# A change to a kernel

A Trainium2 kernel in raw Bass. Each change is traced through the code before it is run; then its result is given, and at the end why.

## The inputs

From the reference program:

~~~python
kernel_name = 'mk_xattn_ffn_d2_seqx_r4_4f4fe9'
~~~

The reference program's inputs, by name, type and shape:

~~~text
x: float32 [16, 256, 256]
ctx_1024: float32 [16, 256, 256]
L0_xattn_Wk: float32 [256, 256]
L0_xattn_Wv: float32 [256, 256]
L0_xattn_bv: float32 [256]
L0_xattn_Wq: float32 [256, 256]
L0_xattn_bq: float32 [256]
L0_xattn_Wo: float32 [256, 256]
L0_xattn_bo: float32 [256]
L0_ffn_ln_g: float32 [256]
L0_ffn_ln_b: float32 [256]
L0_ffn_wq: float32 [256, 256]
L0_ffn_wk: float32 [256, 256]
L0_ffn_wv: float32 [256, 256]
L0_ffn_wo: float32 [256, 256]
L0_ffn_gate_w: float32 [8, 256]
L0_ffn_w1: float32 [8, 256, 1024]
L0_ffn_b1: float32 [8, 1024]
L0_ffn_w2: float32 [8, 1024, 256]
L0_ffn_b2: float32 [8, 256]
L1_xattn_Wq: float32 [256, 256]
L1_xattn_bq: float32 [256]
L1_xattn_Wk: float32 [256, 256]
L1_xattn_bk: float32 [256]
L1_xattn_Wv: float32 [256, 256]
L1_xattn_bv: float32 [256]
L1_ffn_wq: float32 [256, 256]
L1_ffn_bq: float32 [256]
L1_ffn_wk: float32 [256, 256]
L1_ffn_bk: float32 [256]
L1_ffn_wv: float32 [256, 256]
L1_ffn_bv: float32 [256]
L1_ffn_wo: float32 [256, 256]
L1_ffn_bo: float32 [256]
L1_ffn_ln1_g: float32 [256]
L1_ffn_ln1_b: float32 [256]
L1_ffn_ln2_g: float32 [256]
L1_ffn_ln2_b: float32 [256]
L1_ffn_wr: float32 [256, 8]
L1_ffn_w1: float32 [8, 256, 1024]
L1_ffn_b1: float32 [8, 1024]
L1_ffn_w2: float32 [8, 1024, 256]
L1_ffn_b2: float32 [8, 256]
~~~

## The kernel

This version passes the check below. Parts that the changes do not touch are left out, as marked.

~~~python
from contextlib import ExitStack
from itertools import product as product_of
import concourse.bass as bass
from concourse import mybir
F32 = mybir.dt.float32
F32R = mybir.dt.float32r
I32 = mybir.dt.int32
ALU = mybir.AluOpType
ACT = mybir.ActivationFunctionType
AX = mybir.AxisListType.X
P = 128
EPS = 1e-5
SLOT = 32
PARTS = 3
MROW = PARTS * SLOT
C_MASK = {8: 0, 16: 4}
C_SEL, C_HALF, C_EPS, C_FIRST, C_BASE, C_TRI, C_IDENT, C_PAST, C_ID, C_ALL = 8, 12, 16, 20, 28, 36, 164, 292, 296, 328
ROW = 256 + 4
def now(eng, value):
    eng.compute_val(value)
    return value
def wait_first(eng, static, sem, value):
    value = now(eng, value)
    eng.wait_ge(*static)
    eng.wait_ge(sem, value)
class Events:
    def __init__(self, sem, names):
        self.sem, self.names, self.done = sem, names.split(), []
    def start(self, eng):
        eng.sem_inc(self.sem, 1)
    def before(self, rnd):
        return rnd * len(self.names) + 1
    def at(self, rnd, name):
        return rnd * len(self.names) + self.names.index(name) + 2
    def tick(self, name):
        assert self.names[len(self.done) % len(self.names)] == name, (self.names, self.done, name)
        self.done.append(name)
        return self.sem, 1
class Heads:
    def __init__(self, name, width, D, sem):
        self.width = width
        self.nh = SLOT // width
        self.slots = D // SLOT
# ... lines 44 to 57 left out
        self.os = sem(f"{name}_os")
def chain(*threads):
    for thread in threads:
        yield from thread
def steps(thread, n):
    for _ in range(n):
        next(thread)
def weave(main, side, n_main, n_side, tail):
    done = 0
    for i in range(n_main):
        next(main)
        while done < n_side and done * (n_main - tail) < (i + 1) * n_side:
            next(side)
            done += 1
    steps(side, n_side - done)
def idle(n):
    return iter([0] * n)
LIN1, LIN2, POST, HEADS_B, HEADS_D = 12, 18, 5, 26, 13
def schedule(fori, n, lin1, lin2, post, heads_b, heads_d, masks_b, masks_d):
    def round_(r, b=True, p=True, l=True, d=True, ahead=True, last=False):
        nxt = lin1(r + 1) if ahead else iter(())
        side = post(r - 2, last) if p else iter(())
        steps(side, 3 if p else 0)
        if b:
            masks_b(r)
        side = chain(side, lin2(r - 1, ahead) if l else iter(()), (next(nxt) for _ in range(2 * ahead)))
        weave(heads_b(r) if b else iter(()), side, HEADS_B * b, (POST - 3) * p + LIN2 * l + 2 * ahead, TAIL_B)
        steps(nxt, 2 * ahead)
        if d:
            masks_d(r - 1)
        weave(heads_d(r - 1) if d else iter(()), nxt, HEADS_D * d, (LIN1 - 4) * ahead, TAIL_D)
    round_(-1, b=False, p=False, l=False, d=False)
    round_(0, p=False, l=False, d=False)
    round_(1, p=False)
    with fori(2, n - 1) as r:
        round_(r)
    round_(n - 1, ahead=False)
    round_(n, b=False, ahead=False, last=True)
    round_(n + 1, b=False, l=False, d=False, ahead=False, last=True)
TAIL_B, TAIL_D = 5, 3
def layers(nc, a, out, scratch, sem, ident, ones, cst, logits, bank):
    B, S, D = a["x"].shape
    NE, _, FD = a["L0_ffn_w1"].shape
    DC, FC = D // P, FD // P
    assert S == 2 * P and DC == 2 and FC == 8 and B % NE == 0
    x_d = a["x"].rearrange("b (t p) d -> b p t d", p=P)
    ctx_d = a["ctx_1024"].rearrange("b (t p) d -> b p t d", p=P)
    res_d = out[0:B * S, :].rearrange("(b t p) d -> b p t d", p=P, t=2)
    tok_d = scratch["tokens"].rearrange("(b t p) d -> b p t d", p=P, t=2)
    w1_d = a["L0_ffn_w1"].rearrange("e (c p) f -> e p c f", p=P)
    w2_d = a["L0_ffn_w2"].rearrange("e (f p) d -> e p f d", p=P)
    with ExitStack() as stack:
        def sb(name, shape, dt=F32):
            return stack.enter_context(nc.sbuf_tensor(name, shape, dt))
        def tile(name, dt=F32):
            return sb(name, [P, 2, D], dt)
        MA, WA, MC, WvC = tile("MA"), tile("WA"), tile("MC"), tile("WvC")
        wB = {n: tile(f"wB_{n}") for n in ("wq", "wk", "wv", "wo")}
        wD = {n: tile(f"wD_{n}") for n in ("wq", "wk", "wv", "wo")}
        wr = sb("wr", [P, DC, NE])
        cols, b1T = sb("cols", [P, 24]), sb("b1T", [P, B, FC])
        rowA, rowbvC, rowu, rowbvD, rowboD, rowg2, rowb2 = (
# ... lines 120 to 126 left out
        AO = {8: tile("AO0"), 16: tile("AO1")}
        zT, prT, AOTD, H2T, XP, YD = pT, AOT, pT, XFT, XF, X2
        QH, QL, KH, KL = (t[:, :, :].bitcast(F32R) for t in (PR, cT, tile("KH"), AOT))
        diag = sb("diag", [P, 2, P])
        bn, mv = sb("bn", [P, 2, 6]), sb("mv", [P, 2, 2])
        uw, rr = sb("uw", [P, 4]), sb("rr", [P, 4])
        st = sb("st", [P, 20])
        W1, W2, B2 = sb("W1", [P, DC, FD]), sb("W2", [P, FC, D]), sb("B2", [P, 1, D])
        HT = sb("HT", [P, FC, 2 * P])
        KS = HT[:, :, :].rearrange("p (c g) t -> p c g t", c=DC)
        KSs = HT
        QS = {8: sb("QS0", [P, 8, D], F32R), 16: sb("QS1", [P, 8, D], F32R)}
        KM = {8: sb("KM0", [P, 8, 4, D], F32R), 16: sb("KM1", [P, 8, 2, D], F32R)}
        MX, MH, MT = sb("MX", [P, 2, 2, 4]), sb("MH", [P, 2, 2, 4], F32R), sb("MT", [P, 2, 2, P])
        PT = sb("PT", [P, 8, 2, D])
        VA = {w: sb(f"VA{w}", [P, 2, D // w * (w + 1) + SLOT - w - 1]) for w in (8, 16)}
        OS = sb("OS", [P, 8, D])
        rh = sb("rh", [P, 4, 4, 4])
        raw = {n: PT[:, i, :, :] for i, n in enumerate(("WqA", "WkA", "WvA", "WoA", "WqC", "WkC"))}
        vecs, b1rows = OS[0:24, 0, 0:P], OS[:, 1, 0:P]
        def halves(b):
            return bank[b][:, :].rearrange("p (c t) -> p c t", c=2)
        def row(t):
            return t[:, :, :].broadcast_to([P, 2, D])
        COLS = ["L0_xattn_bv", "L0_xattn_bq", "L0_ffn_ln_g", "L0_ffn_ln_b", "L1_xattn_bq", "L1_xattn_bk",
                "L1_ffn_bq", "L1_ffn_bk", "L1_ffn_ln1_g", "L1_ffn_ln1_b",
                "L1_ffn_ln2_g", "L1_ffn_ln2_b"]
        NV = 2 * len(COLS)
        def col(name, c):
            i = 2 * COLS.index(name) + c
            return cols[:, i:i + 1]
        s_load, s_zero, s_cst, s_setpe, s_set = (sem(n) for n in ("s_load", "s_zero", "s_cst", "s_setpe", "s_set"))
        s_x, s_cxA, s_cxC, s_w, s_store = (sem(n) for n in ("s_x", "s_cxA", "s_cxC", "s_w", "s_store"))
        s_stack = {(s, w): sem(f"s_stack_{w}{s}") for s in "BD" for w in "kq"}
        STACKED = 16 * PARTS * 4
        h0, h1 = Heads("h0", 8, D, sem), Heads("h1", 16, D, sem)
        pe = {"A": Events(sem("pe_A"), "nT cxT qT s pT cT o"),
              "B1": Events(sem("pe_B1"), "nT k q v"), "HB": Events(sem("pe_HB"), "os0 os1 os2 os3"),
              "B2": Events(sem("pe_B2"), "aoT wo xfT f0 f1 f2 f3 y"),
              "C": Events(sem("pe_C"), "nT cxT qT self s pT cT o"),
              "D1": Events(sem("pe_D1"), "nT k q v"), "HD": Events(sem("pe_HD"), "os0 os1"),
              "D2": Events(sem("pe_D2"), "aoT wo nT lg")}
        dve = {"A": Events(sem("dve_A"), "bn mv uw n cxT max nb pT rs x"),
               "B1": Events(sem("dve_B1"), "bn mv uw y n kl ql v"), "HB": Events(sem("dve_HB"), "rh0 os0 rh1 os1 rh2 os2 rh3 os3"),
               "B2": Events(sem("dve_B2"), "aoT xf xfT x"),
               "C": Events(sem("dve_C"), "bn mv uw n cxT c0 c max mxs mxc nb z rs diag pT x"),
               "D1": Events(sem("dve_D1"), "bn mv uw y n kl ql v"), "HD": Events(sem("dve_HD"), "rh0 os0 rh1 os1"),
               "D2": Events(sem("dve_D2"), "aoT xp bn mv uw n h2T lg")}
        pool = {"A": Events(sem("pool_A"), "r xb"), "B1": Events(sem("pool_B1"), "r"), "HB": Events(sem("pool_HB"), "x1 y"),
                "B2": Events(sem("pool_B2"), "xb"), "C": Events(sem("pool_C"), "r xb prT"), "D1": Events(sem("pool_D1"), "r yb"),
                "D2": Events(sem("pool_D2"), "r g h2 res")}
        act = {"A": Events(sem("act_A"), "nT qT exp cT"), "B1": Events(sem("act_B1"), "zT kh qh mask0 mask1"),
               "B2": Events(sem("act_B2"), "f0 f1 f2 f3"), "C": Events(sem("act_C"), "nT qT exp pn cT"),
               "D1": Events(sem("act_D1"), "zT kh qh mask0 mask1")}
        def wait(eng, table, part, rnd, name):
            eng.wait_ge(table[part].sem, table[part].at(rnd, name))
        block = stack.enter_context(nc.Block())
        rows = lambda n: a[n].rearrange("(c p) d -> p c d", p=P)
        loads = [(raw[n], rows(f"L0_xattn_{n[:2]}" if n[2] == "A" else f"L1_xattn_{n[:2]}")) for n in raw]
        loads += [(WvC[:, :, :], rows("L1_xattn_Wv"))]
        loads += [(w[n][:, :, :], rows(f"{layer}_ffn_{n}")) for w, layer in ((wB, "L0"), (wD, "L1")) for n in w]
# ... lines 188 to 194 left out
        NLOAD = 16 * len(loads)
        NSET = 11
        @block.sync
        def _(sp):
            def load_x(b):
                sp.dma_start(X0[:, :, :], x_d[b]).then_inc(s_x, 16)
            def load_cx(b, s):
                sp.dma_start(CX[:, :, :], ctx_d[b]).then_inc(s, 16)
            def load_w(b):
                e = now(sp, b % NE)
                sp.dma_start(W1[:, :, :], w1_d[e]).then_inc(s_w, 16)
                sp.dma_start(W2[:, :, :], w2_d[e]).then_inc(s_w, 16)
                sp.dma_start(B2[:, 0, :], a["L0_ffn_b2"][e].partition_broadcast(P)).then_inc(s_w, 16)
            def ready(table, part, rnd, name):
                value = now(sp, table[part].at(rnd, name))
                sp.wait_ge(s_cst, 1)
                sp.wait_ge(table[part].sem, value)
            load_x(0)
            load_cx(0, s_cxA)
            for dst, src in loads:
                sp.dma_start(dst, src).then_inc(s_load, 16)
            load_w(0)
            sp.wait_ge(s_cst, 1)
            slots_d = scratch["slots"].rearrange("(n p r) d -> n p (r d)", p=P, r=4)
            zeros = HT[:, :, :].rearrange("p f t -> p (f t)")
            for i in range(slots_d.shape[0]):
                sp.dma_start(slots_d[i], zeros[:, 0:4 * ROW]).then_inc(s_zero, 16)
            sp.wait_ge(s_zero, 16 * slots_d.shape[0])
            sp.sem_inc(s_store, 16)
            def stacks(part, s, width, b):
                for w, name, parts, heads_, rests_ in (("k", "kl", (0, 0, 1), KH, KL), ("q", "ql", (0, 1, 0), QH, QL)):
                    now(sp, b)
                    ready(dve, part, b, name)
                    dst = KS if w == "k" else QS[width][:, :, :].rearrange("p (c g) t -> p c g t", c=DC)
                    for k, rest in enumerate(parts):
                        for g in range(4):
                            src = (rests_ if rest else heads_)[g * SLOT:(g + 1) * SLOT, :, :].bitcast(F32)
                            sp.dma_start(dst[k * SLOT:(k + 1) * SLOT, :, g, :].bitcast(F32), src).then_inc(s_stack[s, w], 16)
            def lin1(b):
                first = isinstance(b, int) and b == 0
                yield from idle(6)
                if not first:
                    ready(pe, "A", b, "cT")
                    load_cx(now(sp, b - 1), s_cxC)
                else:
                    ready(pe, "A", b, "cT")
                    load_cx(1, s_cxA)
                    ready(dve, "A", b, "n")
                    ready(pool, "A", b, "xb")
                    load_x(1)
                yield
                yield from idle(3)
                stacks("B1", "B", 8, b)
                yield
                yield
            def lin2(b, more):
                yield from idle(6)
                if not (isinstance(b, int) and b == B - 1):
                    nb = now(sp, b + 1)
                    ready(pe, "B2", b, "y")
                    ready(pool, "B2", b, "xb")
                    load_w(nb)
                yield
                yield from idle(5)
                ready(pe, "C", b, "cT")
                if more:
                    nb = now(sp, b + 2)
                    load_cx(nb, s_cxA)
                    load_x(nb)
                elif b == B - 2:
                    load_cx(B - 1, s_cxC)
                yield
                yield from idle(3)
                stacks("D1", "D", 16, b)
                yield
                yield
            def post(b, last):
                yield from idle(2)
                ready(pool, "D2", b, "h2")
                sp.dma_start(tok_d[now(sp, b)], H2[:, :, :]).then_inc(s_store, 16)
                ready(pool, "D2", b, "res")
                sp.dma_start(res_d[now(sp, b)], RES[:, :, :]).then_inc(s_store, 16)
                yield
                yield from idle(2)
            schedule(sp.Fori, B, lin1, lin2, post, lambda b: idle(HEADS_B), lambda b: idle(HEADS_D), lambda b: None, lambda b: None)
            sp.wait_ge(s_store, 16 + B * 32)
        @block.gpsimd
        def _(g):
            def ready(sem_, value):
                wait_first(g, (s_cst, 1), sem_, value)
            g.memset(HT[:, :, :], 0.0).then_inc(s_cst, 1)
            g.memset(MT[:, :, :, :], 0.0)
            for w in VA:
                g.memset(VA[w][:, :, :], 0.0)
                g.memset(QS[w][:, :, :].bitcast(F32), 0.0)
                g.memset(KM[w][:, :, :, :].bitcast(F32), 0.0)
            g.memset(ones[:, :], 1.0).then_inc(s_cst, 1)
            def power(part, b):
                ready(dve[part].sem, dve[part].at(b, "uw"))
                g.tensor_tensor(rr[:, :], uw[:, :], cst[:, C_HALF:C_HALF + 4], ALU.pow).then_inc(*pool[part].tick("r"))
            g.wait_ge(s_load, NLOAD)
            g.wait_ge(s_set, NSET)
            for events in pool.values():
                events.start(g)
            def lin1(b):
                power("A", b)
                yield
                ready(dve["A"].sem, dve["A"].at(b, "n"))
                g.tensor_tensor(XB[:, :, :], X0[:, :, :], row(rowA), ALU.add).then_inc(*pool["A"].tick("xb"))
                yield
                yield from idle(5)
                power("B1", b)
                yield
                yield from idle(4)
            def heads_b(b):
                yield from idle(HEADS_B - 1)
                if not (isinstance(b, int) and b == 0):
                    ready(dve["B2"].sem, dve["B2"].at(b - 1, "x"))
                ready(dve["B1"].sem, dve["B1"].at(b, "n"))
                g.tensor_copy(X1c[:, :, :], X1[:, :, :]).then_inc(*pool["HB"].tick("x1"))
                g.tensor_copy(Yc[:, :, :], Y[:, :, :]).then_inc(*pool["HB"].tick("y"))
                yield
            def lin2(b, more):
                yield from idle(3)
                ready(s_w, b * 48 + 48)
                ready(pool["HB"].sem, pool["HB"].at(b, "x1"))
                ready(pool["D2"].sem, pool["D2"].before(b))
                g.tensor_tensor(XB[:, :, :], X1c[:, :, :], row(B2), ALU.add).then_inc(*pool["B2"].tick("xb"))
                yield
                yield from idle(2)
                power("C", b)
                yield
                ready(dve["C"].sem, dve["C"].at(b, "n"))
                g.tensor_tensor(XB[:, :, :], X2[:, :, :], row(rowbvC), ALU.add).then_inc(*pool["C"].tick("xb"))
                yield
                yield
                ready(act["C"].sem, act["C"].at(b, "qT"))
                g.tensor_tensor(prT[:, :, :], qT[:, :, :], nT[:, :, :], ALU.mult).then_inc(*pool["C"].tick("prT"))
                yield
                yield from idle(3)
                power("D1", b)
                yield
                ready(dve["D1"].sem, dve["D1"].at(b, "y"))
                g.tensor_tensor(YB[:, :, :], YD[:, :, :], row(rowboD), ALU.add).then_inc(*pool["D1"].tick("yb"))
                yield
                yield from idle(3)
            def post(b, last):
                yield
                power("D2", b)
                yield
                ready(s_store, 16 + b * 32)
                ready(dve["D2"].sem, dve["D2"].at(b, "n"))
                g.tensor_tensor(XB[:, :, :], N[:, :, :], row(rowg2), ALU.mult).then_inc(*pool["D2"].tick("g"))
                ready(pool["D2"].sem, pool["D2"].at(b, "g"))
                g.tensor_tensor(H2[:, :, :], XB[:, :, :], row(rowb2), ALU.add).then_inc(*pool["D2"].tick("h2"))
                g.tensor_tensor(RES[:, :, :], X3[:, :, :], XP[:, :, :], ALU.add).then_inc(*pool["D2"].tick("res"))
                yield
                yield from idle(2)
            schedule(g.Fori, B, lin1, lin2, post, heads_b, lambda b: idle(HEADS_D), lambda b: None, lambda b: None)
        @block.tensor
        def _(t):
            mm = t.matmul
            t.wait_ge(s_load, NLOAD)
            t.wait_ge(s_cst, 2)
            def turn(b, src):
                for c in range(2):
                    for r in range(2):
                        i = t.transpose(halves(b)[:, c, r * P:(r + 1) * P], src[:, r, c * P:(c + 1) * P], ident)
                return i
            def product(b, lhsT, rhs, m=2, last=True):
                for o in range(m):
                    for c in range(2):
                        i = mm(halves(b)[:, o, :], lhsT[:, c, o * P:(o + 1) * P], rhs[:, c, :], start=c == 0, stop=last and c == 1)
                return i
# ... lines 369 to 387 left out
                i = mm(bank[2][:, 0:D], col("L0_xattn_bv", c).broadcast_to([P, P]), nT[:, c, :], start=c == 0, stop=c == 1)
            i.then_inc(s_setpe, 1)
            for c in range(2):
                i = mm(bank[3][:, 0:D], col("L1_xattn_bk", c).broadcast_to([P, P]), qT[:, c, :], start=c == 0, stop=c == 1)
            i.then_inc(s_setpe, 1)
            t.wait_ge(s_set, NSET)
            for events in pe.values():
                events.start(t)
            def heads(part, before, s, h, b):
                V, K, Q, per = VA[h.width], KM[h.width], QS[h.width], h.width + 1
                base = {n: now(t, b * v) for n, v in dict(scored=h.slots * h.units, head=h.heads, slot=h.slots, group=h.groups).items()}
                for i, p in product_of(range(h.slots + 3), range(h.pairs)):
                    if (i, p) == (0, 0):
                        wait(t, act, before, b, "mask0")
                        t.wait_ge(s_stack[s, "q"], b * STACKED + STACKED)
                    if (i, p) == (h.slots // 2, 0):
                        wait(t, act, before, b, "mask1")
                    if i < h.slots:
                        for u in range(2 * p, 2 * p + 2):
                            r, pair = divmod(u, h.pairs)
                            n = i * h.units + u
                            if n >= 2:
                                t.wait_ge(h.maxed, base["scored"] + (n - 1))
                            mm(halves(n % 2), Q[0:MROW, i, r * P:(r + 1) * P], K[0:MROW, i, 2 * pair:2 * pair + 2, :], start=True, stop=True).then_inc(h.scored, 1)
                    if 1 <= i <= h.slots and p == 0:
                        t.wait_ge(h.parted, base["slot"] + i)
                        if i >= 2:
                            t.wait_ge(h.rows, base["slot"] + (i - 1))
                        for r in range(2):
                            x = t.transpose(bank[5][:, r * P:(r + 1) * P], MT[:, (i - 1) % 2, r, :], ident)
                        x.then_inc(h.turned, 1)
                    if 2 <= i <= h.slots + 1:
                        slot = i - 2
                        if p == 0:
                            t.wait_ge(h.rows, base["slot"] + (slot + 1))
                        for j in range(2 * p, 2 * p + 2):
# ... lines 424 to 426 left out
                            for kc in range(2):
                                x = mm(halves(2 + n % 2)[:, kc, :], K[:, slot, j, kc * P:(kc + 1) * P], Q[:, slot, :], start=True, stop=True)
                            x.then_inc(h.st, 1)
                    if i >= 3 and p == h.pairs - 1 and (i - 2) * h.nh % 4 == 0:
# ... lines 431 to 453 left out
            def lin1(b):
                yield from idle(2)
                if isinstance(b, int) and b < 2:
                    if b:
                        wait(t, dve, "B1", 0, "v")
                else:
                    wait(t, dve, "D1", b - 2, "v")
                E = pe["A"]
                wait(t, dve, "A", b, "n")
                turn(6, N).then_inc(*E.tick("nT"))
                t.wait_ge(s_cxA, b * 16 + 16)
                turn(7, CX).then_inc(*E.tick("cxT"))
                yield
                wait(t, act, "A", b, "nT")
                product(6, MA, nT).then_inc(*E.tick("qT"))
                yield
                wait(t, act, "A", b, "qT")
                wait(t, dve, "A", b, "cxT")
                product(7, qT, cxT).then_inc(*E.tick("s"))
                yield
                wait(t, act, "A", b, "exp")
                turn(6, PR).then_inc(*E.tick("pT"))
                yield
                wait(t, dve, "A", b, "pT")
                product(7, CX, pT).then_inc(*E.tick("cT"))
                yield
                wait(t, act, "A", b, "cT")
                product(6, cT, WA).then_inc(*E.tick("o"))
                yield
                yield
                E = pe["B1"]
                wait(t, dve, "B1", b, "n")
                turn(7, N).then_inc(*E.tick("nT"))
                yield
                wait(t, act, "B1", b, "zT")
                product(7, wB["wk"], zT).then_inc(*E.tick("k"))
                product(6, wB["wq"], zT).then_inc(*E.tick("q"))
                yield
                wait(t, dve, "B1", b, "ql")
                product(6, zT, wB["wv"]).then_inc(*E.tick("v"))
                yield
            def lin2(b, more):
                E = pe["B2"]
                if isinstance(b, int) and b == 0:
                    wait(t, dve, "B1", 1, "v")
                else:
                    wait(t, dve, "D2", b - 1, "lg")
# ... lines 501 to 510 left out
                for k in range(4):
                    if k >= 2:
                        wait(t, act, "B2", b, f"f{k - 2}")
                    product(7 - k % 2, W1[:, :, 2 * k * P:], XFT).then_inc(*E.tick(f"f{k}"))
                    if k % 2:
                        yield
                wait(t, act, "B2", b, "f3")
                for r in range(2):
                    for f in range(FC):
# ... lines 520 to 525 left out
                E = pe["C"]
# ... lines 527 to 530 left out
                yield
                wait(t, act, "C", b, "nT")
                product(6, MC, nT).then_inc(*E.tick("qT"))
                yield
# ... lines 535 to 541 left out
                yield
                wait(t, act, "C", b, "pn")
                turn(7, PR).then_inc(*E.tick("pT"))
                yield
# ... lines 546 to 552 left out
                yield
                wait(t, act, "C", b, "cT")
                product(7, cT, WvC).then_inc(*E.tick("o"))
                yield
                yield
                E = pe["D1"]
                wait(t, dve, "D1", b, "n")
                turn(6, N).then_inc(*E.tick("nT"))
                yield
                wait(t, act, "D1", b, "zT")
                product(6, wD["wk"], zT).then_inc(*E.tick("k"))
                product(7, wD["wq"], zT).then_inc(*E.tick("q"))
                yield
                wait(t, dve, "D1", b, "ql")
                product(7, zT, wD["wv"]).then_inc(*E.tick("v"))
                yield
            def post(b, last):
                E = pe["D2"]
                if last:
                    wait(t, dve, "D1", b, "v")
                else:
                    wait(t, dve, "B1", b + 2, "v")
                turn(6, AO[16]).then_inc(*E.tick("aoT"))
                yield
                wait(t, dve, "D2", b, "aoT")
                product(7, AOTD, wD["wo"]).then_inc(*E.tick("wo"))
                yield
                yield
                wait(t, dve, "D2", b, "n")
                turn(6, N).then_inc(*E.tick("nT"))
                yield
                wait(t, dve, "D2", b, "h2T")
                for r in range(2):
                    for c in range(2):
                        x = mm(bank[7][:, r * NE:(r + 1) * NE], H2T[:, c, r * P:(r + 1) * P], wr[:, c, :], start=c == 0, stop=c == 1)
                x.then_inc(*E.tick("lg"))
                yield
            schedule(t.Fori, B, lin1, lin2, post, lambda b: heads("HB", "B1", "B", h0, b), lambda b: heads("HD", "D1", "D", h1, b), lambda b: None, lambda b: None)
        @block.vector
        def _(v):
# ... lines 593 to 602 left out
            for n, (dst, b) in enumerate(((nT, 2), (qT, 3), (cxT, 4))):
                v.wait_ge(s_setpe, 2 + n)
                v.tensor_copy(dst[:, :, :], halves(b)).then_inc(s_set, 1)
            for n, (dst, b) in enumerate(((MA, 5), (WA, 6), (MC, 7))):
                v.wait_ge(s_setpe, 5 + n)
                v.tensor_copy(dst[:, :, :], halves(b)).then_inc(s_set, 1)
            v.wait_ge(s_setpe, 8)
            v.tensor_copy(qkbias[:, :], bank[0][:, NV:NV + 4]).then_inc(s_set, 1)
# ... lines 611 to 619 left out
            def moments(part, X, b):
                E = dve[part]
                for r in range(2):
                    x = v.bn_stats(bn[:, r, :], X[:, r, :])
                x.then_inc(*E.tick("bn"))
                wait_first(v, (s_cst, 2), E.sem, E.at(b, "bn"))
                for r in range(2):
                    x = v.bn_aggr(mv[:, r, :], bn[:, r, :])
                x.then_inc(*E.tick("mv"))
                wait(v, dve, part, b, "mv")
                v.tensor_scalar(uw[:, 0:2], mv[:, :, 1], EPS, None, ALU.add)
                v.tensor_scalar(uw[:, 2:4], mv[:, :, 1], 1.0 + EPS, EPS * EPS, ALU.mult, ALU.add).then_inc(*E.tick("uw"))
            def norm(dst, X, k):
                for r in range(2):
                    x = v.tensor_scalar(dst[:, r, :], X[:, r, :], mv[:, r, 0:1], rr[:, k + r:k + r + 1], ALU.subtract, ALU.mult)
                return x
            def take(part, bnk, dst, b, name):
                wait(v, pe, part, b, name)
                v.tensor_copy(dst[:, :, :], halves(bnk)).then_inc(*dve[part].tick(name))
            def rests(part, b, qbank, kbank, bias):
                for n, bnk, head, rest, name in (("k", kbank, KH, KL, "L1_ffn_bk"), ("q", qbank, QH, QL, "L1_ffn_bq")):
                    wait(v, act, part, b, n + "h")
                    if bias:
                        for c in range(2):
                            x = v.scalar_tensor_tensor(rest[:, c, :], halves(bnk)[:, c, :], col(name, c), head[:, c, :].bitcast(F32), ALU.add, ALU.subtract)
                    else:
                        x = v.tensor_tensor(rest, halves(bnk), head.bitcast(F32), ALU.subtract)
                    x.then_inc(*dve[part].tick(n + "l"))
            def values(part, b, w, bnk, bias):
                wait(v, pe, part, b, "v")
                for r in range(2):
                    dst = VA[w][:, r, 0:D // w * (w + 1)].rearrange("p (h d) -> p h d", d=w + 1)[:, :, 0:w]
                    src = halves(bnk)[:, r, :].rearrange("p (h d) -> p h d", d=w)
                    if bias:
                        x = v.tensor_tensor(dst, src, rowbvD[:, 0, :].rearrange("p (h d) -> p h d", d=w), ALU.add)
                    else:
                        x = v.tensor_copy(dst, src)
                x.then_inc(*dve[part].tick("v"))
            def heads(part, h, b):
                E, Q = dve[part], QS[h.width]
# ... lines 660 to 681 left out
                for q in range(h.groups // 2):
                    half, r = divmod(q, 2)
                    ps = bank[q % 2][:, :].rearrange("p (g j d) -> p g j d", g=4, j=4)
                    wait(v, pe, part, b, f"os{q}")
                    v.reciprocal(rh[:, q, :, :], ps[:, :, :, h.width]).then_inc(*E.tick(f"rh{q}"))
                    wait(v, dve, part, b, f"rh{q}")
                    v.tensor_tensor(AO[h.width][:, r, half * per:(half + 1) * per].rearrange("p (g j d) -> p g j d", g=4, j=4), ps[:, :, :, 0:h.width],
                                    rh[:, q, :, :].unsqueeze(3).broadcast_to([P, 4, 4, h.width]), ALU.mult).then_inc(*E.tick(f"os{q}"))
                    yield
            def lin1(b):
                E = dve["A"]
                v.wait_ge(s_x, b * 16 + 16)
                moments("A", X0, b)
                yield
                wait(v, pool, "A", b, "r")
                norm(N, X0, 0).then_inc(*E.tick("n"))
                yield
                take("A", 7, cxT, b, "cxT")
                yield
                yield
                wait(v, pe, "A", b, "s")
                v.tensor_reduce(st[:, 0:2], halves(7), AX, ALU.max).then_inc(*E.tick("max"))
                wait(v, dve, "A", b, "max")
                v.tensor_scalar(st[:, 2:4], st[:, 0:2], -float(D) ** -0.5, None, ALU.mult).then_inc(*E.tick("nb"))
                yield
                take("A", 6, pT, b, "pT")
                v.reciprocal(st[:, 6:8], st[:, 4:6]).then_inc(*E.tick("rs"))
                yield
                yield
                v.wait_ge(pool["HB"].sem, pool["HB"].before(b))
                wait(v, pe, "A", b, "o")
                wait(v, pool, "A", b, "xb")
                wait(v, dve, "A", b, "rs")
                for r in range(2):
                    x = v.scalar_tensor_tensor(X1[:, r, :], halves(6)[:, r, :], st[:, 6 + r:7 + r], XB[:, r, :], ALU.mult, ALU.add)
                x.then_inc(*E.tick("x"))
                wait(v, dve, "A", b, "x")
                moments("B1", X1, b)
                yield
                E = dve["B1"]
                wait(v, pool, "B1", b, "r")
                norm(Y, X1, 0).then_inc(*E.tick("y"))
                norm(N, X1, 2).then_inc(*E.tick("n"))
                yield
                yield
                rests("B1", b, 6, 7, False)
                yield
                values("B1", b, 8, 6, False)
                yield
            def lin2(b, more):
                E = dve["B2"]
# ... lines 733 to 748 left out
                E = dve["C"]
# ... lines 750 to 770 left out
                yield
                wait(v, act, "C", b, "pn")
                v.tensor_tensor(st[:, 14:16], st[:, 4:6], st[:, 8:10], ALU.add).then_inc(*E.tick("z"))
                wait(v, dve, "C", b, "z")
# ... lines 775 to 790 left out
                E = dve["D1"]
                wait(v, pool, "D1", b, "r")
                norm(YD, X3, 0).then_inc(*E.tick("y"))
                norm(N, X3, 2).then_inc(*E.tick("n"))
# ... lines 795 to 800 left out
            def post(b, last):
                E = dve["D2"]
                take("D2", 6, AOTD, b, "aoT")
                yield
                wait(v, pe, "D2", b, "wo")
                wait(v, pool, "D1", b, "yb")
                v.tensor_tensor(XP[:, :, :], halves(7), YB[:, :, :], ALU.add).then_inc(*E.tick("xp"))
                wait(v, dve, "D2", b, "xp")
                moments("D2", XP, b)
                yield
                wait(v, pool, "D2", b, "r")
                norm(N, XP, 0).then_inc(*E.tick("n"))
                yield
                wait(v, pe, "D2", b, "nT")
                for c in range(2):
                    x = v.tensor_scalar(H2T[:, c, :], halves(6)[:, c, :], col("L1_ffn_ln2_g", c), col("L1_ffn_ln2_b", c), ALU.mult, ALU.add)
                x.then_inc(*E.tick("h2T"))
                yield
                wait(v, pe, "D2", b, "lg")
                v.tensor_copy(logits[:, bass.ts(b, 2), :], bank[7][:, 0:2 * NE].rearrange("p (t e) -> p t e", t=2)).then_inc(*E.tick("lg"))
                yield
            schedule(v.Fori, B, lin1, lin2, post, lambda b: heads("HB", h0, b), lambda b: heads("HD", h1, b), lambda b: None, lambda b: None)
        @block.scalar
        def _(s_):
            s_.wait_ge(s_set, NSET)
            for events in act.values():
                events.start(s_)
            def take(part, bnk, dst, b, name, tick=None):
                wait(s_, pe, part, b, name)
                s_.activation(dst[:, :, :], halves(bnk), ACT.Copy).then_inc(*act[part].tick(tick or name))
            def take_cols(part, bnk, dst, b, name, tick, scale=None, bias=None):
                wait(s_, pe, part, b, name)
                for c in range(2):
                    kw = {} if scale is None else {"scale": col(scale, c)}
                    x = s_.activation(dst[:, c, :], halves(bnk)[:, c, :], ACT.Identity, bias=bias(c), **kw)
                x.then_inc(*act[part].tick(tick))
            def masks(part, s, w, b):
                s_.wait_ge(s_stack[s, "k"], b * STACKED + STACKED)
                for half in range(2):
                    for j in range(SLOT // w):
                        x = s_.activation(KM[w][0:MROW, 4 * half:4 * half + 4, j, :], KSs[0:MROW, 4 * half:4 * half + 4, :], ACT.Copy,
                                          scale=cst[0:MROW, C_MASK[w] + j:C_MASK[w] + j + 1])
                    x.then_inc(*act[part].tick(f"mask{half}"))
            def heads(n_steps, h, b):
                base = {n: now(s_, b * k) for n, k in dict(head=h.heads, group=h.groups).items()}
                def outputs(grp):
                    s_.wait_ge(h.pv, base["group"] + (grp + 1))
                    s_.activation(OS[:, grp, :], bank[4][:, 0:D], ACT.Copy).then_inc(h.os, 1)
                for i, p in product_of(range(h.slots + 3), range(h.pairs)):
                    for j in range(2 * p, 2 * p + 2) if 2 <= i <= h.slots + 1 else ():
                        n = (i - 2) * h.nh + j
                        s_.wait_ge(h.st, base["head"] + (n + 1))
                        if n >= 8:
                            s_.wait_ge(h.pv, base["group"] + (n // 4 - 1))
# ... lines 855 to 857 left out
                    yield
                yield from idle(n_steps - (h.slots + 3) * h.pairs)
            def lin1(b):
                yield from idle(2)
                take("A", 6, nT, b, "nT")
                yield
                take_cols("A", 6, qT, b, "qT", "qT", bias=lambda c: qkbias[:, c:c + 1])
                yield
                wait(s_, dve, "A", b, "nb")
                for r in range(2):
                    x = s_.activation(PR[:, r, :], halves(7)[:, r, :], ACT.Exp, bias=st[:, 2 + r:3 + r], scale=float(D) ** -0.5, accum_out=st[:, 4 + r:5 + r])
                x.then_inc(*act["A"].tick("exp"))
                yield
                yield
                take("A", 7, cT, b, "cT")
                yield
                yield from idle(2)
                take_cols("B1", 7, zT, b, "nT", "zT", "L0_ffn_ln_g", lambda c: col("L0_ffn_ln_b", c))
                yield
                take("B1", 7, KH, b, "k", "kh")
                take("B1", 6, QH, b, "q", "qh")
                yield
                yield
            def lin2(b, more):
                yield from idle(3)
                for k in range(4):
                    for f in (2 * k, 2 * k + 1):
                        if f % 2 == 0:
                            wait_first(s_, (s_set, NSET), pe["B2"].sem, pe["B2"].at(b, f"f{k}"))
                        x = s_.activation(HT[:, f, :], halves(7 - k % 2)[:, f % 2, :], ACT.Gelu, bias=b1T[:, bass.ts(b, 1), f])
                    x.then_inc(*act["B2"].tick(f"f{k}"))
                    if k % 2:
                        yield
                yield from idle(3)
                take("C", 6, nT, b, "nT")
                yield
                take_cols("C", 6, qT, b, "qT", "qT", bias=lambda c: qkbias[:, 2 + c:3 + c])
                yield
                wait(s_, dve, "C", b, "nb")
                for r in range(2):
                    x = s_.activation(PR[:, r, :], halves(6)[:, r, :], ACT.Exp, bias=st[:, 2 + r:3 + r], accum_out=st[:, 4 + r:5 + r])
                x.then_inc(*act["C"].tick("exp"))
                for r in range(2):
                    x = s_.activation(st[:, 8 + r:9 + r], bank[7][:, r:r + 1], ACT.Exp, bias=st[:, 2 + r:3 + r])
                x.then_inc(*act["C"].tick("pn"))
                yield
                yield
                take("C", 6, cT, b, "cT")
                yield
                yield from idle(2)
                take_cols("D1", 6, zT, b, "nT", "zT", "L1_ffn_ln1_g", lambda c: col("L1_ffn_ln1_b", c))
                yield
                take_cols("D1", 6, KH, b, "k", "kh", bias=lambda c: col("L1_ffn_bk", c))
                take_cols("D1", 7, QH, b, "q", "qh", bias=lambda c: col("L1_ffn_bq", c))
                yield
                yield
            schedule(s_.Fori, B, lin1, lin2, lambda b, last: idle(POST), lambda b: heads(HEADS_B, h0, b), lambda b: heads(HEADS_D, h1, b),
                     lambda b: masks("B1", "B", 8, b), lambda b: masks("D1", "D", 16, b))
def experts(nc, a, out, scratch, sem, ident, ones, cst, logits, bank):
    B, S, D = a["x"].shape
    T = B * S
    NE, _, FD = a["L1_ffn_w1"].shape
    NT, DC, FC = T // P, D // P, FD // P
    CAP = -(-T // 4)
    GAIN = 1.0 - 0.2
    HALF = 512
    HT4 = HALF // P
    NH = CAP // HALF
# ... lines 926 to 929 left out
    slots_d = scratch["slots"].rearrange("(e h r p) d -> (e h) p r d", h=NH, r=HT4, p=P)
    with ExitStack() as stack:
        def sb(name, shape, dt=F32):
            return stack.enter_context(nc.sbuf_tensor(name, shape, dt))
        def table(name):
            return sb(name, [P, NT, NE])
        pr, eq, key, m1, m2, l2, cum, tot, run, loc1, loc2, keep = (
            table(n) for n in ("pr", "eq", "key", "m1", "m2", "l2", "cum", "tot", "run", "loc1", "loc2", "keep"))
# ... lines 938 to 941 left out
        RING = 8
# ... lines 943 to 962 left out
        def load_weights(sp, i, e):
            sp.dma_start(W1[i][:, :, :], w1_d[e]).then_inc(s_w[i], 16)
            sp.dma_start(W2[i][:, :, :], w2_d[e]).then_inc(s_w[i], 16)
            sp.dma_start(B2[i][:, 0, :], a["L1_ffn_b2"][e].partition_broadcast(P)).then_inc(s_w[i], 16)
        @block.sync
        def _(sp):
# ... lines 969 to 977 left out
            for i in range(2):
                sp.dma_start(xg[i][:, :, :], slots_d[i]).then_inc(s_xg[i], 16)
            with sp.Fori(0, NE // 2) as k:
                ahead = [now(sp, (k * 4 + j + 2) % (NE * NH)) for j in range(4)]
# ... lines 982 to 985 left out
                for j in range(4):
                    sp.wait_ge(s_xt, turned[j])
                    sp.wait_ge(s_meta, known[j])
                    sp.dma_start(xg[j % 2][:, :, :], slots_d[ahead[j]]).then_inc(s_xg[j % 2], 16)
                    if j % 2 == 1:
                        sp.wait_ge(s_yb, done[j])
# ... lines 992 to 997 left out
        def _(g):
            g.dma_start(out[T:T + P, :], cst[:, 0:D]).then_inc(s_add, 16)
            g.wait_ge(s_routed, 1)
            for n in range(NT):
                g.wait_ge(s_tk[n % RING], 16 * (n // RING + 1))
                g.wait_ge(s_pay, n + 1)
                for put in (put1, put2):
                    g.indirect_dma_start(out=scratch["slots"], out_offset=bass.IndirectOffsetOnAxis(ap=put[:, n:n + 1], axis=0),
                                         in_=tk[:, n % RING, :], in_offset=None,
                                         bounds_check=NE * CAP - 1, oob_is_err=False).then_inc(s_sc[n % RING], 16)
            g.sem_inc(s_added, 1)
            with g.Fori(0, NE // 2) as k:
                for j in range(4):
                    for r in range(HT4):
# ... lines 1012 to 1017 left out
                        g.indirect_dma_start(out=out, out_offset=bass.IndirectOffsetOnAxis(ap=rows_[j % 2][:, r:r + 1], axis=0),
                                             in_=yo[j % 2][:, r, :], in_offset=None,
                                             bounds_check=T + P - 1, oob_is_err=True, compute_op=ALU.add).then_inc(s_add, 16)
        @block.tensor
        def _(t):
# ... lines 1023 to 1026 left out
            for i, m in enumerate((m1, m2)):
                t.wait_ge(s_ex, 1 + i)
                mm(bank[2 * i][:, 0:NT * NE], cst[:, C_TRI:C_TRI + P], flat(m), start=True, stop=True)
                mm(bank[2 * i + 1][:, 0:NT * NE], ones, flat(m), start=True, stop=True).then_inc(s_cum, 1)
            t.wait_ge(s_routed, 1)
            t.sem_inc(s_xt, 1)
            t.sem_inc(s_y, 1)
            def turn(i):
                for c in range(DC):
                    for r in range(HT4):
                        x = t.transpose(bank[c][:, r * P:(r + 1) * P], xg[i][:, r, c * P:(c + 1) * P], ident)
                x.then_inc(s_xt, 1)
            t.wait_ge(s_xg[0], 16)
            turn(0)
            with t.Fori(0, NE // 2) as k:
                for j in range(4):
                    u = k * 4 + j
                    i = j // 2
                    t.wait_ge(s_xv, u * DC + DC)
                    t.wait_ge(s_w[i], k * 48 + 48)
                    for f in range(FC):
# ... lines 1048 to 1081 left out
        def _(v):
            count = [0]
            def link(ins):
                count[0] += 1
                ins.then_inc(s_d, 1)
                v.wait_ge(s_d, count[0])
            def each(x):
                return x[:, :].unsqueeze(2).broadcast_to([P, NT, NE])
            def const(c):
                return cst[:, c:c + NE].unsqueeze(1).broadcast_to([P, NT, NE])
            A = lambda x: x[:, :, :]
            tt, sc = v.tensor_tensor, v.tensor_scalar
            link(v.tensor_reduce(mx[:, :], A(logits), AX, ALU.max))
            link(tt(A(pr), A(logits), each(mx), ALU.subtract))
            def first_max(src, m, dst):
                link(tt(A(eq), A(src), each(m), ALU.is_equal))
                link(tt(A(key), A(eq), const(C_FIRST), ALU.mult))
                link(v.tensor_reduce(kx[:, :], A(key), AX, ALU.max))
                link(tt(A(dst), A(key), each(kx), ALU.is_equal))
# ... lines 1101 to 1128 left out
            def use(m, loc, t_, g_, f_, put):
                link(v.scalar_tensor_tensor(A(keep), A(loc), float(CAP), A(m), ALU.is_lt, ALU.mult))
                link(v.tensor_reduce(g_[:, :], A(keep), AX, ALU.add))
                link(tt(A(key), A(keep), A(pr), ALU.mult))
                link(v.tensor_reduce(t_[:, :], A(key), AX, ALU.add))
                link(sc(A(key), A(loc), float(CAP - 1), None, ALU.min))
                link(tt(A(key), A(key), const(C_BASE), ALU.add))
                link(tt(A(key), A(key), A(m), ALU.mult))
                link(v.tensor_reduce(f_[:, :], A(key), AX, ALU.add))
                link(sc(w[:, :], g_[:, :], -float(NE * CAP), float(NE * CAP), ALU.mult, ALU.add))
                link(tt(w[:, :], w[:, :], f_[:, :], ALU.add))
                link(v.tensor_copy(put[:, :], w[:, :]))
# ... lines 1141 to 1163 left out
            def take(i):
                for c in range(DC):
                    v.tensor_copy(xgT[i][:, c, :], bank[c][:, :]).then_inc(s_xv, 1)
# ... lines 1167 to 1188 left out
def program(nc, a, out):
    B, S, D = a["x"].shape
    T, NE = B * S, a["L1_ffn_w1"].shape[0]
    CAP = -(-T // 4)
    scratch = {n: nc.dram_tensor(f"{n}_dram", shape, F32, kind="Internal").ap()
               for n, shape in (("tokens", (T, D)), ("slots", (NE * CAP, ROW)))}
    with ExitStack() as stack:
        def sem(name):
            return stack.enter_context(nc.semaphore(name))
        cst_t = stack.enter_context(nc.sbuf_tensor("cst", [P, C_ALL], F32))
        ones_t = stack.enter_context(nc.sbuf_tensor("ones", [P, P], F32))
        logits = stack.enter_context(nc.sbuf_tensor("logits", [P, T // P, NE], F32))
        bank = [stack.enter_context(nc.psum_tensor(f"bank{i}", [P, 512], F32)) for i in range(8)]
# ... lines 1202 to 1204 left out
_UNUSED = ("L0_ffn_gate_w",)
# ... lines 1206 to 1209 left out
    for width, at in C_MASK.items():
# ... lines 1211 to 1222 left out
def kernel(**inputs):
# ... lines 1224 to 1230 left out
    B, S, D = named["x"].shape
    named["constants"] = constants(named["L1_ffn_w1"].shape[0], -(-B * S // 4), B * S)
    for name, v in named.items():
        arrays[f"in_{name}_dram"] = v
        args[name] = nc.dram_tensor(f"in_{name}_dram", v.shape, _mybir.dt.from_np(v.dtype), kind="ExternalInput").ap()
    out = nc.dram_tensor("out_0_dram", (B * S + P, D), _mybir.dt.from_np(named["x"].dtype), kind="ExternalOutput").ap()
# ... lines 1237 to 1240 left out
~~~

## The check

Each version is built for the chip and then run in the instruction-level simulator with its race detector on. The run must end, and the outputs must be finite and agree with the reference within bounds. A version can fail by a data race, a semaphore race, a deadlock, NaN or inf, wrong values, a read of memory that it has not written, or a refusal by the build. The simulator fills memory that was never written with NaN and refuses most reads of bytes that still belong to an earlier tile.

## Change 1, to the kernel above

~~~diff
--- before.py
+++ after.py
@@ -73,19 +73,21 @@
 def idle(n):
     return iter([0] * n)
 LIN1, LIN2, POST, HEADS_B, HEADS_D = 12, 18, 5, 26, 13
+LEAD_POST, LEAD_LIN1, AHEAD = 2, 2, 2
+TAIL_B, TAIL_D = 5, 3
 def schedule(fori, n, lin1, lin2, post, heads_b, heads_d, masks_b, masks_d):
     def round_(r, b=True, p=True, l=True, d=True, ahead=True, last=False):
         nxt = lin1(r + 1) if ahead else iter(())
         side = post(r - 2, last) if p else iter(())
-        steps(side, 3 if p else 0)
+        steps(side, LEAD_POST * p)
         if b:
             masks_b(r)
-        side = chain(side, lin2(r - 1, ahead) if l else iter(()), (next(nxt) for _ in range(2 * ahead)))
-        weave(heads_b(r) if b else iter(()), side, HEADS_B * b, (POST - 3) * p + LIN2 * l + 2 * ahead, TAIL_B)
-        steps(nxt, 2 * ahead)
+        side = chain(side, lin2(r - 1, ahead) if l else iter(()), (next(nxt) for _ in range(AHEAD * ahead)))
+        weave(heads_b(r) if b else iter(()), side, HEADS_B * b, (POST - LEAD_POST) * p + LIN2 * l + AHEAD * ahead, TAIL_B)
+        steps(nxt, LEAD_LIN1 * ahead)
         if d:
             masks_d(r - 1)
-        weave(heads_d(r - 1) if d else iter(()), nxt, HEADS_D * d, (LIN1 - 4) * ahead, TAIL_D)
+        weave(heads_d(r - 1) if d else iter(()), nxt, HEADS_D * d, (LIN1 - AHEAD - LEAD_LIN1) * ahead, TAIL_D)
     round_(-1, b=False, p=False, l=False, d=False)
     round_(0, p=False, l=False, d=False)
     round_(1, p=False)
@@ -94,7 +96,6 @@
     round_(n - 1, ahead=False)
     round_(n, b=False, ahead=False, last=True)
     round_(n + 1, b=False, l=False, d=False, ahead=False, last=True)
-TAIL_B, TAIL_D = 5, 3
 def layers(nc, a, out, scratch, sem, ident, ones, cst, logits, bank):
     B, S, D = a["x"].shape
     NE, _, FD = a["L0_ffn_w1"].shape
@@ -144,6 +145,12 @@
         rh = sb("rh", [P, 4, 4, 4])
         raw = {n: PT[:, i, :, :] for i, n in enumerate(("WqA", "WkA", "WvA", "WoA", "WqC", "WkC"))}
         vecs, b1rows = OS[0:24, 0, 0:P], OS[:, 1, 0:P]
+        PART_RESTS = {"k": (False, False, True), "q": (False, True, False)}
+        def stacked(width, w, part, g):
+            stack_ = KS if w == "k" else QS[width][:, :, :].rearrange("p (c g) t -> p c g t", c=DC)
+            src = {"k": (KH, KL), "q": (QH, QL)}[w][PART_RESTS[w][part]]
+            return (stack_[part * SLOT:(part + 1) * SLOT, :, g, :].bitcast(F32),
+                    src[g * SLOT:(g + 1) * SLOT, :, :].bitcast(F32))
         def halves(b):
             return bank[b][:, :].rearrange("p (c t) -> p c t", c=2)
         def row(t):
@@ -158,7 +165,8 @@
         s_load, s_zero, s_cst, s_setpe, s_set = (sem(n) for n in ("s_load", "s_zero", "s_cst", "s_setpe", "s_set"))
         s_x, s_cxA, s_cxC, s_w, s_store = (sem(n) for n in ("s_x", "s_cxA", "s_cxC", "s_w", "s_store"))
         s_stack = {(s, w): sem(f"s_stack_{w}{s}") for s in "BD" for w in "kq"}
-        STACKED = 16 * PARTS * 4
+        s_rests = {(s, w): sem(f"s_rests_{w}{s}") for s in "BD" for w in "kq"}
+        STACKED, RESTED = 16 * (PARTS - 1) * 4, 16 * 4
         h0, h1 = Heads("h0", 8, D, sem), Heads("h1", 16, D, sem)
         pe = {"A": Events(sem("pe_A"), "nT cxT qT s pT cT o"),
               "B1": Events(sem("pe_B1"), "nT k q v"), "HB": Events(sem("pe_HB"), "os0 os1 os2 os3"),
@@ -222,14 +230,13 @@
             sp.wait_ge(s_zero, 16 * slots_d.shape[0])
             sp.sem_inc(s_store, 16)
             def stacks(part, s, width, b):
-                for w, name, parts, heads_, rests_ in (("k", "kl", (0, 0, 1), KH, KL), ("q", "ql", (0, 1, 0), QH, QL)):
+                for w in "kq":
                     now(sp, b)
-                    ready(dve, part, b, name)
-                    dst = KS if w == "k" else QS[width][:, :, :].rearrange("p (c g) t -> p c g t", c=DC)
-                    for k, rest in enumerate(parts):
-                        for g in range(4):
-                            src = (rests_ if rest else heads_)[g * SLOT:(g + 1) * SLOT, :, :].bitcast(F32)
-                            sp.dma_start(dst[k * SLOT:(k + 1) * SLOT, :, g, :].bitcast(F32), src).then_inc(s_stack[s, w], 16)
+                    ready(act, part, b, w + "h")
+                    for part_, rest in enumerate(PART_RESTS[w]):
+                        for g in range(4) if not rest else ():
+                            dst, src = stacked(width, w, part_, g)
+                            sp.dma_start(dst, src).then_inc(s_stack[s, w], 16)
             def lin1(b):
                 first = isinstance(b, int) and b == 0
                 yield from idle(6)
@@ -292,6 +299,12 @@
             def power(part, b):
                 ready(dve[part].sem, dve[part].at(b, "uw"))
                 g.tensor_tensor(rr[:, :], uw[:, :], cst[:, C_HALF:C_HALF + 4], ALU.pow).then_inc(*pool[part].tick("r"))
+            def rests(part, s, width, b):
+                for w in "kq":
+                    ready(dve[part].sem, dve[part].at(b, w + "l"))
+                    for i in range(4):
+                        dst, src = stacked(width, w, PART_RESTS[w].index(True), i)
+                        g.dma_start(dst, src).then_inc(s_rests[s, w], 16)
             g.wait_ge(s_load, NLOAD)
             g.wait_ge(s_set, NSET)
             for events in pool.values():
@@ -305,7 +318,10 @@
                 yield from idle(5)
                 power("B1", b)
                 yield
-                yield from idle(4)
+                yield from idle(2)
+                rests("B1", "B", 8, b)
+                yield
+                yield
             def heads_b(b):
                 yield from idle(HEADS_B - 1)
                 if not (isinstance(b, int) and b == 0):
@@ -337,7 +353,10 @@
                 ready(dve["D1"].sem, dve["D1"].at(b, "y"))
                 g.tensor_tensor(YB[:, :, :], YD[:, :, :], row(rowboD), ALU.add).then_inc(*pool["D1"].tick("yb"))
                 yield
-                yield from idle(3)
+                yield
+                rests("D1", "D", 16, b)
+                yield
+                yield
             def post(b, last):
                 yield
                 power("D2", b)
@@ -400,6 +419,7 @@
                     if (i, p) == (0, 0):
                         wait(t, act, before, b, "mask0")
                         t.wait_ge(s_stack[s, "q"], b * STACKED + STACKED)
+                        t.wait_ge(s_rests[s, "q"], b * RESTED + RESTED)
                     if (i, p) == (h.slots // 2, 0):
                         wait(t, act, before, b, "mask1")
                     if i < h.slots:
@@ -836,6 +856,7 @@
                 x.then_inc(*act[part].tick(tick))
             def masks(part, s, w, b):
                 s_.wait_ge(s_stack[s, "k"], b * STACKED + STACKED)
+                s_.wait_ge(s_rests[s, "k"], b * RESTED + RESTED)
                 for half in range(2):
                     for j in range(SLOT // w):
                         x = s_.activation(KM[w][0:MROW, 4 * half:4 * half + 4, j, :], KSs[0:MROW, 4 * half:4 * half + 4, :], ACT.Copy,
~~~

### Trace

1. The diff by hunk.
 - `schedule`: `LEAD_POST`, `LEAD_LIN1`, `AHEAD` are named. Post runs 2 steps before `masks_b` instead of 3, and the third joins the weave. The `TAIL_*` names move up.
 - `stacked` and `PART_RESTS`: destination (`KS` or `QS`) and source (`KH/KL/QH/QL`) views.
 - Semaphores: four `s_rests`; `STACKED` goes from 192 to 128, `RESTED` = 64.
 - SP `stacks`: head copies only, gated by act `kh`/`qh` instead of dve `kl`/`ql`.
 - Pool: new `rests` issues the rest copies from the gpsimd queue, in lin1 and lin2.
 - PE `heads` and act `masks`: one added wait each on `s_rests`.

2. Step counts. Is every generator still the right length?
 - Pool lin1: steps 0 and 1, idle 2–6, `power("B1")` 7, idle 8–9, rests 10, empty 11. That is 12 = LIN1. SP stacks and vector `rests` are also at step 10.
 - Pool lin2: idle 0–2, `xb` 3, idle 4–5, `power("C")` 6, `xb` 7, empty 8, `prT` 9, idle 10–12, `power("D1")` 13, `yb` 14, empty 15, rests 16, empty 17. That is 18, and SP's D1 stacks are at 16.
 - Weave for a middle round: `n_side` = 3 + 18 + 2 = 23. Post has 2 + 3 = 5 steps, lin1 has 2 + 2 + 8 = 12.
 - Round 1 (`p=False`) gives 20. Round n+1 (`b=False`, `l=False`) has no main, and `steps(side, 3)` finishes post. Counts agree.

3. Post's third step now follows the first heads step. Could that deadlock or clobber something?
 - Vector step 2 waits pool D2 `r`, produced in step 1. Pool's `h2` waits dve `n`, and SP waits `h2` and `res`; all of these lie in the same step on every engine.
 - `mv` is next written by lin2's moments and `rr` by Pool's `power("C")` in lin2, which still come after post on each engine. The printed heads lines use `rh` and `AO`, not those. PE's post step 3 reads `N` after waiting dve D2 `n`.
 - Lines 660–681 of the vector heads are left out, so whatever else they use is not judged. Nothing printed breaks.

4. Is the mapping unchanged? The old k parts were (0,0,1) and q (0,1,0); `PART_RESTS` is the same as booleans. `.index(True)` gives 2 for k and 1 for q. Heads are 2 parts × 4 groups × 16 = 128, rests 4 × 16 = 64, matching the constants. Both sides of each copy are bitcast to F32, so the gpsimd copy neither casts nor touches PSUM. It is a legal SBUF copy, and `stacked` is defined after `KS` and `QS`.

5. Semaphore reuse: could an increment for round b+1 meet the wait for b? Round b+1's k rests need dve `kl`, which waits act `kh`, which follows act's `masks` for b, where `s_rests` ≥ b·64+64 was waited. The q rests need `ql` ← act `qh` ← pe `q`, which follows the PE heads wait for b. The same chains hold for `s_stack`. These semaphores have no race.

6. Source lifetime. `KL` is `AOT`, `QL` is `cT`, `QH` is `PR`. After B1(r), `AOT` is next written in lin2(r-1) of round r by the B2 take, whose PE partner follows heads (0,0); that waits `mask0`, and act's mask waited `s_rests` k. The next write of `cT` is act's C `cT`, behind pe C `cT`, behind the same heads step with `s_rests[s,"q"]`. For D1, `exp` at lin1 step 4 overwrites `PR` behind pe `s`, after heads_d (0,0) waited `s_stack` q. Sources are held long enough.

7. Destination lifetime in the steady state. `KS` is `HT`, with readers PE `y` and act `masks`. Act `kh` follows pe `k`, and PE matmuls complete in program order as the Trainium skill's TensorE page states, so `y` is done. Masks precede `kh` on ScalarE, a strict FIFO. `QS` is read by heads matmuls that precede pe `q`. Both SP's and the pool's writes come behind these events, which closes the middle trips.

8. First trip, destination side. Who else touches `HT` before B1(0)?
 - Pool memsets it and increments `s_cst`; the pool's later `ready` waits `s_cst`, so that one is ordered.
 - SP then reads it by DMA: `zeros = HT[:, :, :].rearrange("p f t -> p (f t)")` and `sp.dma_start(slots_d[i], zeros[:, 0:4 * ROW])`, 4·260 = 1040 floats of each partition, all 128 partitions.
 - Completion is known only through `sp.wait_ge(s_zero, 16 * slots_d.shape[0])`, on SP.
 In the old code every `KS` write was issued by SP after that wait.

9. Does the new pool write have an equivalent? For b = 0, k, group 0, the pool writes `KS[64:96, :, 0, :]`: with `c` = 0 that is floats 0–255 of `HT` partitions 64–95. Groups 0–3 at `c` = 0 cover floats 0–1023, and group 0 at `c` = 1 starts at 1024. All of that through 1039 lies inside the region the zero copies read.
 The gate is `ready(dve["B1"].sem, dve["B1"].at(0, "kl"))` plus `s_cst` ≥ 1. Going back: `kl` ← act `kh` ← pe B1 `k` ← act `zT` ← pe `nT` ← dve `n` ← the A part.
 The A part's DMA waits are `s_x` ≥ 16 and `s_cxA` ≥ 16, from `load_x(0)` and `load_cx(0, s_cxA)`, both issued before the zero copies. Setup waits use `s_load`, `s_cst`, `s_set`, `s_setpe`; `s_load` also belongs to DMAs issued earlier.

10. Could another line carry `s_zero` to the pool? `sp.sem_inc(s_store, 16)` follows the wait, but the pool waits on `s_store` only in `post`, first in round 2. The head copies' `s_stack` increments come after it too, but act and PE wait on them in masks and heads of round 0, after the pool's round −1 rests. Being later on the DMA path does not help: the Trainium skill's DMA page says two DMAs are not ordered without a completion semaphore, and SP and gpsimd queues interleave on the same engines. Some vector setup lines are left out; none printed suggests an `s_zero` wait there, and SP's own loop is the only visible user.

11. The remaining place is `QS` rows 32–63 for b = 0. The pool's memset of `QS` precedes `memset(ones).then_inc(s_cst, 1)`, and PE waits `s_cst` ≥ 2 before the chain leading to `ql`. Ordered.

12. Weighing: the schedule, counts, semaphores and steady-state buffers hold. The single finding is the first-round gpsimd rest copy into `HT` partitions 64–95 against SP's zero-fill DMAs reading the same bytes, with the only wait on `s_zero` sitting on an engine that no longer issues that write. Deadlock and build refusal have no support. If the zero copies finish early in time the values would still be right, but the accesses stay unordered, which a race detector should report. The forecast is a data race on `HT`/`KS` at the first B1 stack.

Verdict before the run: it fails with a data race (chance of passing: 14 in 100).

### Result

The version failed with a data race.

~~~text
RaceCondition: Single-core race (core 0)
WRITE(HT) without proper synchronization with prior op READ(HT) that updates s_zero to 256, but this WRITE only waited on s_zero >= 0. Both are SDMA packets (numbered per (queue, engine) ring, over the whole run, in the order their producers registered them): prior is packets on HWDGE queue of SP (qSPDynamicHW) engines 0,1,2,3,4,5,6,7,8,9,10,11,12,13,14,15 (#57 on engine 0); current is packets on SWDGE queue 0 (qPoolDynamic) engines 0,1,2,3,4,5,6,7,8,9,10,11,12,13,14,15 (#0 on engine 0): different DMA queues, and nothing but a waited semaphore orders packets across queues. Remedy: wait the ear [cut]
Prior Instruction I-110 :  SP DMACopy out=[dt.float32@slots_dram_set+1996800:[[1040, 128], [1, 1040]]] in=[dt.float32@HT_set:[[2048, 128], [1, 1040]]] queue=qSPDynamicHW mode=Copy oob_is_err=True cce_op=AluOpType.bypass single_packet=False ant_dge_precooked=True  update:S[s_zero]+=16
Current Instruction I-443 :  PL DMACopy wait:S[dve_B1]>=7 out=[dt.float32@HT_set+131072:[[2048, 32], [1024, 2], [1, 256]]] in=[dt.float32@AOT_set:[[512, 32], [256, 2], [1, 256]]] queue=qPoolDynamic mode=Copy oob_is_err=True cce_op=AluOpType.bypass single_packet=False ant_dge_precooked=False  update:S[s_rests_kB]+=16
~~~

## Trying a fix

Steps 8 to 10 found it: I-110, the SP zero copy bringing `s_zero` to 256, reads `HT`; I-443, group 0's pool rest copy, writes it after `dve_B1` reaches 7 (`kl`). The pool needs the full `s_zero` count, once, before its schedule; later rounds inherit that order.

~~~diff
--- before.py
+++ after.py
@@ -307,4 +307,5 @@
                         g.dma_start(dst, src).then_inc(s_rests[s, w], 16)
             g.wait_ge(s_load, NLOAD)
+            g.wait_ge(s_zero, 16 * (scratch["slots"].shape[0] // (4 * P)))
             g.wait_ge(s_set, NSET)
             for events in pool.values():
~~~

The slot rows divided by 512 give 16 copies, so the wait is for 256, after which every zero copy has finished reading `HT`. No cycle arises: SP issues those copies after `s_cst` reaches 1, which the pool's first memset supplies before this wait. Head copies stay behind SP's own wait, and the `QS` memsets are ordered. The remaining risk is a second race in a later round or in left-out lines, and it looks small. Chance of passing: 88 in 100.

The patched version passed the check.

The pass confirms that the wait on `s_zero` removes the reported race and that no other fault shows in the simulator; the patched version was not run on a chip. The patch cures the fault. It holds all of Pool's scheduled work, the first `power("A", b)` included, until the zero copies finish, which gives up that overlap. The same wait just before the first `rests("B1", "B", 8, b)` would be narrower. The split copies and the new post order stay.

## Why change 1 failed

Before the change SP itself issued every `KS` copy, after its own wait for the zero copies, so that completed wait protected the read. The rule that decides the case is in both the message and the Trainium skill's DMA page: between DMAs of different queues, only a waited completion semaphore gives an order.

On a chip a late zero read could put K remainders into slots; whether timing ever allows it is not run.

The trace in hindsight. The forecast was right. Steps 8 and 9 decided it and hold: step 8 named the zero copies' read, step 9 the Pool write and its gate. Step 10 had left open whether an unseen vector setup line carries `s_zero`; the message's "only waited on s_zero >= 0" settles that. Step 6 rested partly on left-out lines for the B2 `aoT` take, and step 3 left the unseen vector heads lines unjudged. The next writers that step 6 names for `AOT` and `cT` are wrong for B1(0): round 0 runs no `lin2`, so `cT` is next written by the A `cT` and `AOT` by the B1 `kl` of `lin1(1)`. Both still come behind the first heads step, so its conclusion stands. The patched version, which keeps the new post order and the split copies, reports no fault there in the simulator.

To carry over. When DMA copies move from one issuing queue to another, list every wait the old engine had executed before issuing them, one-time setup waits included, and check that the new engine's waits carry each one that guards the same bytes.
